# A change to a kernel

A Trainium2 kernel in Tile for eight cores. Each change is traced through the code before it is run; then its result is given, and at the end why.

## The inputs

From the reference program:

~~~python
kernel_name = 'mk_vit_tower_d1_tok_img2048_r4_05d85d'
~~~

The reference program's inputs, by name, type and shape, before any split over the cores:

~~~text
x: bfloat16 [32, 64, 64, 2]
L0_tok_A: bfloat16 [64, 64, 64, 2]
L0_tok_B: bfloat16 [64, 64, 2]
L0_tok_log_dt: bfloat16 [64, 1]
L0_attn_wq: bfloat16 [512, 512]
L0_attn_wk: bfloat16 [512, 512]
L0_attn_wv: bfloat16 [512, 512]
L0_attn_wo: bfloat16 [512, 512]
L0_attn_fq1_w: bfloat16 [32, 32]
L0_attn_fq1_b: bfloat16 [32]
L0_attn_fq2_w: bfloat16 [32, 32]
L0_attn_fq2_b: bfloat16 [32]
L0_attn_fk1_w: bfloat16 [32, 32]
L0_attn_fk1_b: bfloat16 [32]
L0_attn_fk2_w: bfloat16 [32, 32]
L0_attn_fk2_b: bfloat16 [32]
L0_attn_norm_w: bfloat16 [32]
L0_ffn_gate_w: bfloat16 [512, 32]
L0_ffn_w_gate: bfloat16 [32, 512, 192]
L0_ffn_w_up: bfloat16 [32, 512, 192]
L0_ffn_w_down: bfloat16 [32, 192, 512]
~~~

## The kernel

This version passes the check below. Parts that the changes do not touch are left out, as marked.

~~~python
from contextlib import ExitStack
from concourse import bass, mybir
from concourse.masks import make_identity
from concourse.kernels.custom_comms.mesh import tile_mesh_alltoall_device, tile_mesh_allgather_device
F32 = mybir.dt.float32
F32R = mybir.dt.float32r
F16 = mybir.dt.float16
BF = mybir.dt.bfloat16
I32 = mybir.dt.int32
ALU = mybir.AluOpType
AF = mybir.ActivationFunctionType
AX = mybir.AxisListType
PSUM = bass.MemoryType.PSUM
DRAM = bass.MemoryType.DRAM
RG = [list(range(8))]
ALL8 = ("core_a", "core_b", "hbm")
NH = 8
EPS = 1e-5
def input_shard_spec():
    return {
        "x": (None, ALL8, None, None),
        "L0_tok_A": (ALL8, None, None, None),
        "L0_tok_B": (ALL8, None, None),
        "L0_tok_log_dt": (ALL8, None),
    }
def _exp_fp32(nc, pool, out, x, n):
    V = nc.vector
    ki = pool.tile([128, n], I32, name="exp_ki")
    kf = pool.tile([128, n], F32, name="exp_kf")
    r = pool.tile([128, n], F32, name="exp_r")
    q = pool.tile([128, n], F32, name="exp_q")
# ... lines 32 to 39 left out
    r2 = pool.tile([128, n], F32, name="exp_r2")
    q2 = pool.tile([128, n], F32, name="exp_q2")
# ... lines 42 to 51 left out
def kernel(tc, ins, outs):
    nc = tc.nc
    V, S, G, PE = nc.vector, nc.scalar, nc.gpsimd, nc.tensor
    out = outs[0]
    pid = nc.vector.partition_id()
    with (
        tc.tile_pool(name="const", bufs=1) as cp,
        tc.tile_pool(name="attw", bufs=1) as awp,
        tc.tile_pool(name="dram", bufs=1, space=DRAM) as dp,
        tc.tile_pool(name="wts", bufs=7) as wp,
        tc.tile_pool(name="mid", bufs=1) as mp,
    ):
        dt = cp.tile([128, NH], F32, name="dt")
        send = mp.tile([128, 8, 8, 4, 4], F32, name="send")
        recv = mp.tile([128, 8, 8, 4, 4], F32, name="recv")
        wqT = awp.tile([128, 4, 512], BF, name="wqT")
        wkT = awp.tile([128, 4, 512], BF, name="wkT")
        wvT = awp.tile([128, 4, 512], BF, name="wvT")
        woT = awp.tile([128, 4, 4, 128], BF, name="woT")
        fT = awp.tile([128, 4, 128], BF, name="fT")
        fb = awp.tile([128, 4], F32, name="fb")
        fbq = awp.tile([128, 1], F32, name="fbq")
        nw = awp.tile([128, 1], F32, name="nw")
        gw = awp.tile([128, 4, 32], F32, name="gw")
        epst = cp.tile([128, 1], F32, name="epst")
        V.memset(epst[:], EPS)
        warm = cp.tile([128, 1], F32, name="warm")
        S.activation(warm[:], epst[:], AF.Abs_reciprocal_sqrt)
        wz = cp.tile([128, 512], BF, name="wz")
        V.memset(wz[:], 0.0)
        idf = cp.tile([128, 128], F32, name="idf")
        idb = cp.tile([128, 128], BF, name="idb")
        make_identity(nc, idb[:])
        make_identity(nc, idf[:])
        id16 = cp.tile([128, 128], F16, name="id16")
        G.tensor_copy(id16[:], idf[:])
        id2 = cp.tile([128, 128], F16, name="id2")
        G.tensor_scalar(id2[:], idf[:], 2.0, None, ALU.mult)
        idn = cp.tile([128, 128], F16, name="idn")
        G.tensor_scalar(idn[:], idf[:], -1.0, None, ALU.mult)
        with tc.tile_pool(name="ssm", bufs=1) as sp:
            ldt = sp.tile([128, NH], BF, name="ldt")
            nc.sync.dma_start(out=ldt[:], in_=ins["L0_tok_log_dt"].rearrange("h o -> o h").to_broadcast([128, NH]))
            a_raw = sp.tile([128, NH, 64, 2], BF, name="a_raw")
# ... lines 96 to 98 left out
            b_raw = sp.tile([8, 64, 2], BF, name="b_raw")
            nc.scalar.dma_start(out=b_raw[:], in_=ins["L0_tok_B"][:, :, :])
            c_raw = sp.tile([128, 2, 64, 2], BF, name="c_raw")
# ... lines 102 to 105 left out
            wo_nat = sp.tile([128, 4, 512], BF, name="wo_nat")
            for nm in ("wq", "wk", "wv"):
                wnat[nm] = sp.tile([128, 4, 512], BF, name=nm + "_nat")
                nc.sync.dma_start(out=wnat[nm][:], in_=ins["L0_attn_" + nm].rearrange("(c p) d -> p c d", p=128))
            nc.sync.dma_start(out=wo_nat[:], in_=ins["L0_attn_wo"].rearrange("(p b) d -> p b d", b=4))
            f_nat = sp.tile([32, 4, 32], BF, name="f_nat")
            fb_raw = sp.tile([32, 4], BF, name="fb_raw")
            nw_raw = sp.tile([32, 1], BF, name="nw_raw")
# ... lines 114 to 117 left out
            gw_raw = sp.tile([128, 4, 32], BF, name="gw_raw")
            nc.sync.dma_start(out=gw_raw[:], in_=ins["L0_ffn_gate_w"].rearrange("(p b) e -> p b e", b=4))
            GR = range(2)
            def t16(nm, g, bufs=1):
                return sp.tile([128, 4, 128], F16, name=f"{nm}{g}", bufs=bufs)
            Bm = [sp.tile([128, 4, 128], BF, name=f"Bm{g}") for g in GR]
            BT = [sp.tile([128, 4, 128], BF, name=f"BT{g}") for g in GR]
# ... lines 125 to 130 left out
            ldf = sp.tile([128, NH], F32, name="ldf")
            V.tensor_copy(ldf[:], ldt[:])
            _exp_fp32(nc, sp, dt[:], ldf[:], NH)
            hf = sp.tile([128, NH], F32, name="hf")
            V.tensor_scalar(hf[:], dt[:], 0.5, None, ALU.mult)
            h2f = sp.tile([128, NH], F32, name="h2f")
            V.tensor_tensor(h2f[:], hf[:], hf[:], ALU.mult)
            h3f = sp.tile([128, NH], F32, name="h3f")
            V.tensor_tensor(h3f[:], h2f[:], hf[:], ALU.mult)
            h4f = sp.tile([128, NH], F32, name="h4f")
            V.tensor_tensor(h4f[:], h2f[:], h2f[:], ALU.mult)
            with tc.tile_pool(name="ps_s", bufs=1, space=PSUM) as pp:
                pa = [pp.tile([128, 4, 128], F32, name=f"pa{g}") for g in GR]
                pb = [pp.tile([128, 4, 128], F32, name=f"pb{g}") for g in GR]
                pc = [pp.tile([128, 4, 128], F32, name=f"pc{g}") for g in GR]
                trp = pp.tile([128, 8, 128], BF, name="trp")
                smp = pp.tile([128, 2, 256], F32, name="smp")
                def half(t):
                    return t[:].rearrange("p a b -> p (a b)")[:, 0:256].rearrange("p (h m) -> p h m", m=64)
                def bch(t, g):
                    return t[:, 4 * g:4 * g + 4].unsqueeze(2).to_broadcast([128, 4, 128])
                def keep_warm(ps, n):
                    for _ in range(n):
                        PE.matmul(ps, wz[:, 0:128], wz[:])
# ... lines 155 to 161 left out
                for g in GR:
# ... lines 163 to 168 left out
                    S.copy(b2t[:], pb[g][:])
                    B2.append(b2)
                    B2T.append(b2t)
                    hi_, p0, p1t = t16("HI", g), t16("P0", g), t16("P1T", g)
                    h2i = t16("H2I", g)
# ... lines 174 to 178 left out
                    V.tensor_tensor(p1t[:], p0[:], h2i[:], ALU.add)
                    HI.append(hi_)
                    P1T.append(p1t)
                R2, Q, QT = [], [], []
                for g in GR:
                    for j in range(4):
                        PE.matmul(pa[g][:, j, :], B2T[g][:, j, :], B2[g][:, j, :])
                    for j in range(4):
                        PE.matmul(pb[g][:, j, :], id16[:], id16[:], start=True, stop=False)
                        PE.matmul(pb[g][:, j, :], HI[g][:, j, :], BT[g][:, j, :], start=False, stop=False)
                        PE.matmul(pb[g][:, j, :], B2[g][:, j, :], P1T[g][:, j, :], start=False, stop=True)
                    for j in range(4):
                        PE.matmul(pc[g][:, j, :], id16[:], id16[:], start=True, stop=False)
                        PE.matmul(pc[g][:, j, :], HI[g][:, j, :], Bm[g][:, j, :], start=False, stop=False)
                        PE.matmul(pc[g][:, j, :], P1T[g][:, j, :], B2[g][:, j, :], start=False, stop=True)
                    r2, q, qt = t16("R2", g), t16("Q", g), t16("QT", g)
                    V.tensor_tensor(r2[:], pa[g][:], bch(h4f, g), ALU.mult)
                    S.copy(qt[:], pb[g][:])
                    S.copy(q[:], pc[g][:])
                    R2.append(r2)
                    Q.append(q)
                    QT.append(qt)
                for g in GR:
                    nth, ntl = t16("NTh", g), t16("NTl", g)
                    ntf = sp.tile([128, 4, 128], F32, name=f"NTf{g}")
# ... lines 204 to 207 left out
                    G.tensor_tensor(ntl[:], ntf[:], nth[:], ALU.subtract)
                    NTh.append(nth)
                    NTl.append(ntl)
                X, XT = [], []
                for g in GR:
                    for j in range(4):
                        PE.matmul(pa[g][:, j, :], id16[:], Q[g][:, j, :], start=True, stop=False)
                        PE.matmul(pa[g][:, j, :], QT[g][:, j, :], R2[g][:, j, :], start=False, stop=True)
                    for j in range(4):
                        PE.matmul(pb[g][:, j, :], id16[:], QT[g][:, j, :], start=True, stop=False)
                        PE.matmul(pb[g][:, j, :], R2[g][:, j, :], QT[g][:, j, :], start=False, stop=True)
                    x_, xt_ = t16("X", g), t16("XT", g)
                    S.copy(x_[:], pa[g][:])
                    V.tensor_copy(xt_[:], pb[g][:])
                    X.append(x_)
                    XT.append(xt_)
                Res = []
                for g in GR:
                    for j in range(4):
                        o = pc[g][:, j, :]
                        PE.matmul(o, id16[:], id16[:], start=True, stop=False)
                        PE.matmul(o, idn[:], X[g][:, j, :], start=False, stop=False)
                        PE.matmul(o, NTh[g][:, j, :], X[g][:, j, :], start=False, stop=False)
                        PE.matmul(o, NTl[g][:, j, :], X[g][:, j, :], start=False, stop=True)
                    r_ = t16("Res", g)
                    S.activation(r_[:], pc[g][:], AF.Copy, scale=2.0)
                    Res.append(r_)
                D1T = []
                for g in GR:
# ... lines 237 to 239 left out
                    S.activation(d_[:], pa[g][:], AF.Copy, scale=0.5)
                    D1T.append(d_)
                def evac_embed(ps, nm, g):
                    hi, lo = t16(nm + "h", g, 2), t16(nm + "l", g, 2)
                    L, R = slice(0, 64), slice(64, 128)
                    S.copy(hi[:, :, L], ps)
                    V.tensor_tensor(lo[:, :, L], ps, hi[:, :, L], ALU.subtract)
                    V.tensor_scalar(hi[L, :, R], hi[R, :, L], -1.0, None, ALU.mult)
                    G.tensor_copy(hi[R, :, R], hi[L, :, L])
                    S.activation(lo[L, :, R], lo[R, :, L], AF.Copy, scale=-1.0)
                    G.tensor_copy(lo[R, :, R], lo[L, :, L])
                    return hi, lo
                Ah, Al, Th, Tl = [None] * 2, [None] * 2, [None] * 2, [None] * 2
                L = slice(0, 64)
                for g in GR:
                    psA, psT = half(pc[g]), half(pb[g])
                    for j in range(4):
                        PE.matmul(psT[:, j, :], X[g][:, j, :], id2[:, L], start=True, stop=False)
                        PE.matmul(psT[:, j, :], idn[:], id16[:, L], start=False, stop=False)
                        PE.matmul(psT[:, j, :], Res[g][:, j, :], XT[g][:, j, L], start=False, stop=False)
                        PE.matmul(psT[:, j, :], Res[g][:, j, :], D1T[g][:, j, L], start=False, stop=True)
                    for j in range(4):
                        PE.matmul(psA[:, j, :], id2[:], X[g][:, j, L], start=True, stop=False)
                        PE.matmul(psA[:, j, :], idn[:], id16[:, L], start=False, stop=False)
                        PE.matmul(psA[:, j, :], XT[g][:, j, :], Res[g][:, j, L], start=False, stop=False)
                        PE.matmul(psA[:, j, :], D1T[g][:, j, :], Res[g][:, j, L], start=False, stop=True)
                    Th[g], Tl[g] = evac_embed(psT, "T", g)
                    Ah[g], Al[g] = evac_embed(psA, "A", g)
                bde = sp.tile([8, 2, 64], BF, name="bde")
                cde = sp.tile([128, 2, 2, 64], BF, name="cde")
                bv = sp.tile([128, NH], F16, name="bv")
                Yh = [sp.tile([128, 4, 8, 4, 4], F16, name=f"Yh{g}") for g in GR]
                Yl = [sp.tile([128, 4, 8, 4, 4], F16, name=f"Yl{g}") for g in GR]
# ... lines 273 to 287 left out
                def x_init(g, t_h, t_l):
                    xp = pc[g][:].rearrange("p a b -> p (a b)")[:, 0:4]
                    for j in range(4):
                        b_ = bv[:, 4 * g + j:4 * g + j + 1]
                        PE.matmul(xp[:, j:j + 1], t_h[:, j, :], b_, start=True, stop=False)
                        PE.matmul(xp[:, j:j + 1], t_l[:, j, :], b_, start=False, stop=False)
                        PE.matmul(xp[:, j:j + 1], id16[:], b_, start=False, stop=True)
                    x0 = sp.tile([128, 4], F32, name=f"x0{g}")
                    V.tensor_tensor(x0[:], xp, hf[:, 4 * g:4 * g + 4], ALU.mult)
                    V.tensor_copy(Xch[g][:, :, 0], x0[:])
                    V.tensor_tensor(Xcl[g][:, :, 0], x0[:], Xch[g][:, :, 0], ALU.subtract)
                def y_step(src, dst, A_h, A_l, g):
                    yp = smp[:, g, :].rearrange("p (b h m) -> p b h m", b=2, h=4)
                    for k, b in enumerate(src):
                        for j in range(4):
                            o = yp[:, k, j, :].rearrange("p (r c) -> p r c", r=8)
                            PE.matmul(o, A_h[:, j, :], Yh[g][:, j, :, b, :], start=True, stop=False)
                            PE.matmul(o, A_l[:, j, :], Yh[g][:, j, :, b, :], start=False, stop=False)
                            PE.matmul(o, A_h[:, j, :], Yl[g][:, j, :, b, :], start=False, stop=True)
                    for k, b in enumerate(dst):
                        o = yp[:, k].rearrange("p h (r c) -> p h r c", r=8)
                        S.copy(Yh[g][:, :, :, b, :], o)
                        V.tensor_tensor(Yl[g][:, :, :, b, :], o, Yh[g][:, :, :, b, :], ALU.subtract)
                def x_step(s0, n, d0, T_h, T_l, g):
                    xp = pc[g][:].rearrange("p a b -> p (a b)")[:, 0:128].rearrange("p (h m) -> p h m", h=4)
                    for j in range(4):
                        o = xp[:, j, 0:n]
                        PE.matmul(o, T_h[:, j, :], Xch[g][:, j, s0:s0 + n], start=True, stop=False)
                        PE.matmul(o, T_h[:, j, :], Xcl[g][:, j, s0:s0 + n], start=False, stop=False)
                        PE.matmul(o, T_l[:, j, :], Xch[g][:, j, s0:s0 + n], start=False, stop=True)
                    S.copy(Xch[g][:, :, d0:d0 + n], xp[:, :, 0:n])
                    V.tensor_tensor(Xcl[g][:, :, d0:d0 + n], xp[:, :, 0:n], Xch[g][:, :, d0:d0 + n], ALU.subtract)
                def square(g, want_a=True):
                    psA, psT = half(pa[g]), half(pb[g])
                    ah, al, th, tl = Ah[g], Al[g], Th[g], Tl[g]
# ... lines 323 to 335 left out
                    if want_a:
                        Ah[g], Al[g] = evac_embed(psA, "A", g)
                    return ah, al, th, tl
                def transpose_w(nm, b2):
                    dst = {"wq": wqT, "wk": wkT, "wv": wvT}[nm]
                    src = wnat[nm]
                    for b in (2 * b2, 2 * b2 + 1):
                        for dc in range(4):
                            PE.transpose(trp[:, (b % 2) * 4 + dc, :], src[:, dc, b::4], idb[:])
                    S.copy(dst[:, 2 * b2, :], trp[:, 0:4, :].rearrange("p a d -> p (a d)"))
                    V.tensor_copy(dst[:, 2 * b2 + 1, :], trp[:, 4:8, :].rearrange("p a d -> p (a d)"))
                def prep_f():
                    G.memset(fT[:], 0.0)
                    fps = trp[:].rearrange("p a d -> p (a d)")
                    for i in range(4):
                        PE.transpose(fps[0:32, i * 32:i * 32 + 32], f_nat[:, i, :], idb[0:32, 0:32])
                    for g in range(4):
                        P = slice(32 * g, 32 * g + 32)
                        V.tensor_copy(fT[P, :, P], fps[0:32, 0:128].rearrange("p (i d) -> p i d", i=4))
                        G.tensor_copy(fb[P, :], fb_raw[:])
                        G.tensor_copy(nw[P, :], nw_raw[:])
                    G.tensor_copy(gw[:], gw_raw[:])
                    G.tensor_scalar(fbq[:], fb[:, 0:1], 32 ** -0.5, None, ALU.mult)
                prep_bc()
                for s in range(7):
                    for g in GR:
# ... lines 362 to 365 left out
                        elif s == 1:
                            y_step((0, 1), (2, 3), ah, al, g)
                        else:
                            n = 1 << (s - 2)
                            x_step(0, n, n, th, tl, g)
# ... lines 371 to 377 left out
                for g in GR:
                    for j in range(4):
                        ps = pa[g][:, j, :]
                        yh = Yh[g][:, j].rearrange("p r b c -> p (r b c)")
                        yl = Yl[g][:, j].rearrange("p r b c -> p (r b c)")
                        PE.matmul(ps, Xch[g][:, j, :], yh, start=True, stop=False)
                        PE.matmul(ps, Xch[g][:, j, :], yl, start=False, stop=False)
                        last_k = PE.matmul(ps, Xcl[g][:, j, :], yh, start=False, stop=True)
                    for q in range(2):
                        h = 4 * g + 2 * q
                        src = pa[g][:, 2 * q:2 * q + 2, :].rearrange("p h (r x) -> p h r x", r=8)
                        dst = send[:, :, h:h + 2].rearrange("p r h b c -> p h r (b c)")
                        if q:
                            last_v = V.tensor_copy(dst, src)
                        else:
                            last_s = S.copy(dst, src)
                tile_mesh_alltoall_device(
                    tc, recv[:].rearrange("p s h b c -> p s (h b c)"), send[:].rearrange("p r h b c -> p r (h b c)"),
                    replica_groups=RG)
                with tc.issue_after(last_k.ins), tc.issue_after(last_s.ins), tc.issue_after(last_v.ins):
                    flat = "p a d -> p (a d)"
                    tr = [trp[:].rearrange(flat)] + [x[:].rearrange(flat).bitcast(BF) for x in (pc[0], pb[0], pb[1])]
                    for b2 in range(2):
                        for b in range(2):
                            for dc in range(4):
                                o = (4 * b + dc) * 128
                                PE.transpose(tr[b2][:, o:o + 128], wnat["wv"][:, dc, 2 * b2 + b::4], idb[:])
                        (V.tensor_copy if b2 else S.copy)(wvT[:, 2 * b2:2 * b2 + 2, :].rearrange("p b d -> p (b d)"), tr[b2])
                    for b2 in range(2):
                        for b in range(2):
                            for g in range(4):
                                o = (4 * b + g) * 128
                                PE.transpose(tr[2 + b2][:, o:o + 128], wo_nat[:, 2 * b2 + b, g * 128:g * 128 + 128], idb[:])
                        (V.tensor_copy if b2 else S.copy)(
                            woT[:, 2 * b2:2 * b2 + 2].rearrange("p b g d -> p (b g d)"), tr[2 + b2])
                    keep_warm(smp[:].rearrange("p a b -> p (a b)"), 4)
        onef = cp.tile([128, 128], F32, name="onef")
        G.memset(onef[:], 1.0)
        onem = cp.tile([128, 128], F32, name="onem")
        G.memset(onem[:], 1.0 / 512.0)
        oner = cp.tile([128, 128], F32R, name="oner")
        G.tensor_copy(oner[:], onem[:])
        oneh = cp.tile([128, 2], F32, name="oneh")
        G.memset(oneh[:], 0.5 / 128.0)
        oneb = cp.tile([128, 128], BF, name="oneb")
        G.tensor_copy(oneb[:], onef[:])
        trif = cp.tile([128, 128], F32, name="trif")
        G.affine_select(out=trif[:], in_=onef[:], compare_op=ALU.is_gt, fill=0.0, base=0,
                        pattern=[[1, 128]], channel_multiplier=-1)
        trib = cp.tile([128, 128], BF, name="trib")
        G.tensor_copy(trib[:], trif[:])
        mask = cp.tile([128, 64], F32, name="mask")
        for hb in range(2):
            G.affine_select(out=mask[hb * 64:hb * 64 + 64, :], in_=onef[hb * 64:hb * 64 + 64, 0:64],
                            compare_op=ALU.is_ge, fill=0.0, base=0, pattern=[[1, 64]], channel_multiplier=-1)
        blkf = cp.tile([128, 128], F32, name="blkf")
        G.memset(blkf[:], 0.0)
        for g in range(4):
            G.memset(blkf[32 * g:32 * g + 32, 32 * g:32 * g + 32], 1.0 / 32.0)
        blkr = cp.tile([128, 128], F32R, name="blkr")
        G.tensor_copy(blkr[:], blkf[:])
        ltt = cp.tile([128, 8, 8], F32, name="ltt")
        G.memset(ltt[:], 0.0)
        for r in range(1, 8):
            G.memset(ltt[:, r, 0:r], 1.0)
        ltm = cp.tile([128, 8], F32, name="ltm")
        V.tensor_copy(ltm[:], ltt[:].rearrange("p r s -> p (r s)")[:, bass.ds(pid * 8, 8)])
        def load_pair(j):
            g_ = wp.tile([128, 2, 4, 192], BF, name="wg")
            u_ = wp.tile([128, 2, 4, 192], BF, name="wu")
            d_ = wp.tile([128, 3, 512], BF, name="wd")
            e2 = slice(2 * j, 2 * j + 2)
            nc.sync.dma_start(out=g_[:], in_=ins["L0_ffn_w_gate"][e2].rearrange("e (p k) i -> p e k i", k=4))
            nc.sync.dma_start(out=u_[:], in_=ins["L0_ffn_w_up"][e2].rearrange("e (p k) i -> p e k i", k=4))
            wd = ins["L0_ffn_w_down"]
            nc.sync.dma_start(out=d_[:, 0:2, :], in_=wd[e2, 0:128, :].rearrange("e p d -> p e d"))
            for e in range(2):
                nc.sync.dma_start(out=d_[64 * e:64 * e + 64, 2, :], in_=wd[2 * j + e, 128:192, :])
            w3 = wp.tile([128, 2, 4, 128], BF, name="w3")
            for i, w_ in enumerate((g_, u_)):
                G.tensor_copy(w3[:, i].rearrange("p k (e c) -> p k e c", e=2), w_[:, :, :, 128:192].rearrange("p e k c -> p k e c"))
            return g_, u_, d_, w3
        def rv(t, b0, b1):
            return recv[:].rearrange("p s h b c -> p b c (s h)")[:, b0:b1, 2 * t:2 * t + 2, :]
        h2 = [mp.tile([128, 4, 128], F32, name=f"h2_{t}") for t in range(2)]
        h2b = [mp.tile([128, 4, 128], F16, name=f"h2b_{t}") for t in range(2)]
        xb = mp.tile([128, 4, 256], BF, name="xb")
        lg = mp.tile([128, 2, 32], F32, name="lg")
        rsh = mp.tile([128, 2], F32, name="rsh")
        top = mp.tile([128, 2, 8], F32, name="top")
        rep = mp.tile([128, 2, 32], F32, name="rep")
        nmax = mp.tile([128, 2], F32, name="nmax")
        wt = mp.tile([128, 2, 32], F32, name="wt")
        inn = mp.tile([128, 2, 32], F32, name="inn")
        mb = mp.tile([128, 2, 32], BF, name="mb")
        wsum = mp.tile([128, 2], F32, name="wsum")
        cnt = mp.tile([128, 32], F32, name="cnt")
        call = mp.tile([128, 8, 32], F32, name="call")
        base = mp.tile([128, 32], F32, name="base")
        cl = mp.tile([128, 32, 8], F32, name="cl")
        pos = mp.tile([128, 2, 32], F32, name="pos")
        wtb = mp.tile([128, 2, 32], BF, name="wtb")
        wT = mp.tile([32, 256], BF, name="wT")
        ex = mp.tile([128, 2, 32], F32, name="ex")
        EARLY = 5
        SPLIT = 5
        HOLD = 7
        TT = (slice(0, 128), slice(128, 256))
        ALLT = slice(0, 256)
        with (
            tc.tile_pool(name="moe0", bufs=1) as ep0,
            tc.tile_pool(name="ps_f", bufs=2, space=PSUM) as pf,
            ExitStack() as stack,
        ):
# ... lines 492 to 494 left out
            def gate_up_mm(j, T):
                if j not in weights:
                    weights[j] = load_pair(j)
                wg_, wu_, _, w3_ = weights[j]
                n = T.stop - T.start
                for ch in range(3):
                    gu = cur_pf[turn[0] % len(cur_pf)].tile([128, 2, 256], F32, name="gu")
                    turn[0] += 1
                    for i, ww in enumerate((wg_, wu_)):
                        for b in range(4):
                            st = dict(start=b == 0, stop=b == 3)
                            w_ = ww[:, ch, b, 0:128] if ch < 2 else w3_[:, i, b, :]
                            PE.matmul(gu[:, i, 0:n], w_, xb[:, b, T], **st)
                    yield ch, gu[:, :, 0:n]
            early = {}
            with tc.tile_pool(name="att", bufs=1) as ap, tc.tile_pool(name="ps_w", bufs=6, space=PSUM) as pw:
                def ln1_mean(t):
                    lnp = pw.tile([128, 512], F32, name="w")
                    mean = lnp[:, 0:128].rearrange("p (c i) -> p c i", c=2)
                    for b in range(4):
                        PE.matmul(mean, onem[:], rv(t, b, b + 1)[:, 0], start=b == 0, stop=b == 3)
                    xc = ap.tile([128, 4, 128], F32, name="xc", bufs=2)
                    x2 = ap.tile([128, 4, 128], F32R, name="x2", bufs=2)
                    for q in range(2):
                        B = slice(2 * q, 2 * q + 2)
                        V.tensor_tensor(xc[:, B].rearrange("p b (c i) -> p b c i", c=2), rv(t, 2 * q, 2 * q + 2),
                                        mean.unsqueeze(1).to_broadcast([128, 2, 2, 64]), ALU.subtract)
                        S.activation(x2[:, B], xc[:, B], AF.Square)
                    return xc, x2
                def ln1_norm(xc, x2):
                    lnp = pw.tile([128, 512], F32, name="w")
                    for b in range(4):
                        PE.matmul(lnp[:, 0:128], oner[:], x2[:, b], start=b == 0, stop=b == 3)
                    rs = ap.tile([128, 128], F32, name="rs", bufs=2)
                    S.activation(rs[:], lnp[:, 0:128], AF.Abs_reciprocal_sqrt, bias=epst[:])
                    xn = ap.tile([128, 4, 128], F32, name="xn", bufs=2)
                    xh = ap.tile([128, 4, 128], BF, name="xh", bufs=2)
                    xl = ap.tile([128, 4, 128], BF, name="xl", bufs=2)
                    for q in range(2):
                        B = slice(2 * q, 2 * q + 2)
                        V.tensor_tensor(xn[:, B], xc[:, B], rs[:].unsqueeze(1).to_broadcast([128, 2, 128]), ALU.mult)
                        S.copy(xh[:, B], xn[:, B])
                    for q in range(2):
                        B = slice(2 * q, 2 * q + 2)
                        V.tensor_tensor(xl[:, B], xn[:, B], xh[:, B], ALU.subtract)
                    return xh, xl
                def proj(wT, xh, xl):
                    ps = pw.tile([128, 512], F32, name="w")
                    for i, x_ in enumerate((xh, xl)):
                        for b in range(4):
                            for g in range(4):
                                PE.matmul(ps[:, g * 128:g * 128 + 128], wT[:, b, g * 128:g * 128 + 128], x_[:, b],
                                          start=i + b + g == 0, stop=i + b + g == 7)
                    qh = ap.tile([128, 512], BF, name="qh", bufs=2)
                    ql = ap.tile([128, 512], BF, name="ql", bufs=2)
                    S.copy(qh[:], ps[:])
                    V.tensor_tensor(ql[:], ps[:], qh[:], ALU.subtract)
                    return qh, ql
                def fmap(i0, qh, ql):
                    p1 = pw.tile([128, 512], F32, name="w")
                    p2 = pw.tile([128, 512], F32, name="w")
                    for i, pt in ((i0, p1), (i0 + 1, p2)):
                        PE.matmul(pt[:], fT[:, i, :], qh[:], start=True, stop=False)
                        PE.matmul(pt[:], fT[:, i, :], ql[:], start=False, stop=True)
                    q1 = ap.tile([128, 512], F32, name="q1", bufs=2)
                    if i0 == 0:
                        S.activation(q1[:], p1[:], AF.Identity, bias=fbq[:], scale=32 ** -0.5)
                    else:
                        S.activation(q1[:], p1[:], AF.Identity, bias=fb[:, i0:i0 + 1])
                    fin = ap.tile([128, 4, 128], F32, name=f"fin{i0}", bufs=2)
                    V.scalar_tensor_tensor(fin[:].rearrange("p a b -> p (a b)"), p2[:],
                                           fb[:, i0 + 1:i0 + 2], q1[:], ALU.add, ALU.mult)
                    return fin
                def vproj(xh, xl):
                    ps = pw.tile([128, 512], F32, name="w")
                    for b in range(4):
                        PE.matmul(ps[:], xh[:, b], wvT[:, b, :], start=b == 0, stop=False)
                    for b in range(4):
                        PE.matmul(ps[:], xl[:, b], wvT[:, b, :], start=False, stop=b == 3)
                    v = ap.tile([128, 512], F32, name="v", bufs=2)
                    S.copy(v[:], ps[:])
                    return v
                def warm_up(n):
                    wps = pw.tile([128, 512], F32, name="w")
                    for _ in range(n):
                        PE.matmul(wps[:], wz[:, 0:128], wz[:])
                def scores(qf, kf):
                    sm = ap.tile([128, 4, 4, 64], F32, name="sm", bufs=2)
                    sps = [pw.tile([128, 512], F32, name="w") for i in range(4)]
# ... lines 584 to 590 left out
                    for r in range(4):
                        V.tensor_tensor(sm[:, r], sps[r], mask[:].unsqueeze(1).to_broadcast([128, 4, 64]), ALU.mult)
                    return sm
                def attend(sm, v, pool_, tag):
                    ops = [pool_.tile([128, 512], F32, name=tag) for i in range(2)]
                    ops = [x[:, 0:256].rearrange("p (g i) -> p g i", g=4) for x in ops]
                    for g in range(4):
                        for r in range(4):
                            hd = (g * 4 + r) * 32
                            for bb in range(2):
                                P = slice(64 * bb, 64 * bb + 64)
                                PE.matmul(ops[bb][32 * r:32 * r + 32, g, :], v[P, hd:hd + 32], sm[P, r, g, :])
                    o2s = []
                    for bb in range(2):
                        o2 = ap.tile([128, 256], F32R, name="o2", bufs=4)
                        S.activation(o2[:], ops[bb].rearrange("p g i -> p (g i)"), AF.Square)
                        o2s.append(o2)
                    return ops, o2s
                def rms(ops, o2s):
                    msp = pw.tile([128, 512], F32, name="w")
                    for bb in range(2):
                        PE.matmul(msp[:, 256 * bb:256 * bb + 256], blkr[:], o2s[bb][:])
                    rr = ap.tile([128, 2, 4, 64], F32, name="rr", bufs=2)
                    S.activation(rr[:].rearrange("p b g i -> p (b g i)"), msp[:], AF.Abs_reciprocal_sqrt, bias=epst[:])
                    onh = ap.tile([128, 4, 2, 64], F16, name="onh", bufs=2)
                    onl = ap.tile([128, 4, 2, 64], F16, name="onl", bufs=2)
                    on = ap.tile([128, 4, 2, 64], F32, name="on", bufs=2)
# ... lines 618 to 620 left out
                    for bb in range(2):
                        V.tensor_tensor(onl[:, :, bb, :], on[:, :, bb, :], onh[:, :, bb, :], ALU.subtract)
                    return onh, onl
                def wo_res(t, onh, onl):
                    wps = pw.tile([128, 512], F32, name="w")
                    for i, o_ in enumerate((onh, onl)):
                        for b in range(4):
                            for g in range(4):
# ... lines 629 to 636 left out
                def ln2_mean(t):
                    stp = pw.tile([128, 512], F32, name="w")
                    mean = stp[:, 0:128]
                    for b in range(4):
                        PE.matmul(mean, onem[:], h2[t][:, b], start=b == 0, stop=b == 3)
                    xf = ap.tile([128, 4, 128], F32, name="xf", bufs=2)
                    y2 = ap.tile([128, 4, 128], F32R, name="y2", bufs=2)
                    for q in range(2):
                        B = slice(2 * q, 2 * q + 2)
                        V.tensor_tensor(xf[:, B], h2[t][:, B], mean.unsqueeze(1).to_broadcast([128, 2, 128]), ALU.subtract)
                        S.activation(y2[:, B], xf[:, B], AF.Square)
                    return xf, y2
                def ln2_norm(t, xf, y2, busy=lambda n: None):
                    stp = pw.tile([128, 512], F32, name="w")
# ... lines 651 to 655 left out
                    rs2 = ap.tile([128, 128], F32, name="rs2", bufs=2)
                    S.activation(rs2[:], var, AF.Abs_reciprocal_sqrt, bias=epst[:])
                    busy(3)
                    V.tensor_copy(lg[:, t, :], lgp)
                    V.max(top[:, t, :], lg[:, t, :])
                    V.match_replace(rep[:, t, :], top[:, t, :], lg[:, t, :], -3.0e38)
                    V.tensor_tensor(mb[:, t, :], rep[:, t, :], lg[:, t, :], ALU.not_equal)
                    V.tensor_tensor(xb[:, :, TT[t]], xf[:], rs2[:].unsqueeze(1).to_broadcast([128, 4, 128]), ALU.mult)
                    PE.matmul(vT, rs2[:], oneh[:])
                    V.tensor_copy(rsh[:, t:t + 1], vT[:, 0:1])
                    V.tensor_scalar(nmax[:, t:t + 1], top[:, t, 0:1], rsh[:, t:t + 1], -1.0, ALU.mult, ALU.mult)
                def gate_a():
                    gpt = pw.tile([128, 512], F32, name="w")
                    gps = gpt[:, 0:128].rearrange("p (a e) -> p a e", a=4)
                    PE.matmul(gps[:, 2, :], oneb[:], mb[:, 0, :], start=True, stop=False)
                    PE.matmul(gps[:, 2, :], oneb[:], mb[:, 1, :], start=False, stop=True)
                    PE.matmul(gps[:, 0, :], trib[:], mb[:, 0, :])
                    PE.matmul(gps[:, 1, :], trib[:], mb[:, 1, :], start=True, stop=False)
                    PE.matmul(gps[:, 1, :], oneb[:], mb[:, 0, :], start=False, stop=True)
                    V.tensor_copy(cnt[:], gps[:, 2, :])
                    V.tensor_copy(inn[:], gps[:, 0:2, :])
# ... lines 677 to 687 left out
                        V.tensor_scalar(wt[:, t, :], wt[:, t, :], wsum[:, t:t + 1], None, ALU.mult)
                def gate_b():
                    V.tensor_tensor(cl[:], call[:].rearrange("p r e -> p e r"),
                                    ltm[:].unsqueeze(1).to_broadcast([128, 32, 8]), ALU.mult)
                    V.tensor_reduce(base[:], cl[:], AX.X, ALU.add)
                    V.tensor_tensor(pos[:], inn[:], base[:].unsqueeze(1).to_broadcast([128, 2, 32]), ALU.add)
                    V.scalar_tensor_tensor(wtb[:], pos[:], 1024.0, wt[:], ALU.is_lt, ALU.mult)
                def gate_c():
                    wtt = pw.tile([128, 512], F32, name="w")
                    wtp = wtt[:].bitcast(BF)[0:32, 0:256]
                    for t in range(2):
                        PE.transpose(wtp[:, 128 * t:128 * t + 128], wtb[:, t, :], idb[:])
                    V.tensor_copy(wT[:], wtp)
                with tc.manual_schedule(engines={mybir.EngineType.PE, mybir.EngineType.DVE, mybir.EngineType.Activation}):
                    c0 = ln1_mean(0)
                    warm_up(2)
                    x0 = ln1_norm(*c0)
                    c1 = ln1_mean(1)
                    warm_up(1)
                    q0 = proj(wqT, *x0)
                    x1 = ln1_norm(*c1)
                    k0 = proj(wkT, *x0)
                    v0 = vproj(*x0)
                    qf0 = fmap(0, *q0)
                    kf0 = fmap(2, *k0)
                    q1 = proj(wqT, *x1)
                    sm0 = scores(qf0, kf0)
                    k1 = proj(wkT, *x1)
                    a0 = attend(sm0, v0, pf, "gu")
                    v1 = vproj(*x1)
                    on0 = rms(*a0)
                    qf1 = fmap(0, *q1)
                    kf1 = fmap(2, *k1)
                    wo_res(0, *on0)
                    sm1 = scores(qf1, kf1)
                    dummy = pf.tile([128, 2, 256], F32, name="gu")
                    def busy(n):
                        for _ in range(n):
                            PE.matmul(dummy[:].rearrange("p a b -> p (a b)"), wz[:, 0:128], wz[:])
# ... lines 727 to 731 left out
                    def early_chunks():
                        for j in range(EARLY):
                            gs = ep0.tile([128, 3, 2, 128], BF, name="gs", bufs=EARLY)
                            early[j] = gs
                            for ch, gu in gate_up_mm(j, TT[0]):
                                (V.tensor_copy if ch == 1 else S.copy)(gs[:, ch], gu)
                                yield
                    chunks = early_chunks()
                    def fill(n):
                        for _ in range(n):
                            next(chunks, None)
# ... lines 743 to 757 left out
            ep = stack.enter_context(tc.tile_pool(name="moe", bufs=1))
            wbA = ep.tile([128, 32, 256], BF, name="wbA")
            wbM = ep.tile([128, 16, 256], BF, name="wbM")
            wdr = dp.tile([32, 256], BF, name="wdr")
            with (
                tc.tile_pool(name="ps_acc", bufs=1, space=PSUM) as accp,
                tc.tile_pool(name="ps_f2", bufs=3, space=PSUM) as pf2,
            ):
                H0, H1 = slice(0, 256), slice(256, 512)
                acc = [[(slice(0, 512), accp.tile([128, 512], F32, name="acc0"))],
                       [(H0, accp.tile([128, 256], F32, name="acc1a")), (H1, accp.tile([128, 256], F32, name="acc1b"))]]
                cur_pf = [pf2]
                def send_w():
                    nc.sync.dma_start(out=wdr[:], in_=wT[:])
                    for q in range(2):
                        d = load_w(q)
                    return d
                def load_w(q):
                    nc.sync.dma_start(out=wbA[:, 8 * q:8 * q + 8, :],
                                      in_=wdr[8 * q:8 * q + 8, :].unsqueeze(0).to_broadcast([128, 8, 256]))
                    for e in range(2):
                        d = nc.sync.dma_start(
                            out=wbM[64 * e:64 * e + 64, 4 * q:4 * q + 4, :],
                            in_=wdr[8 * q + e:8 * q + 8:2, :].unsqueeze(0).to_broadcast([64, 4, 256]))
                    return d
                def gate_up(j, T):
                    n = T.stop - T.start
                    res = []
                    for ch, gu in gate_up_mm(j, T):
                        sg = ep.tile([128, n], BF, name=f"sg{n}", bufs=3)
                        S.activation(sg[:], gu[:, 0, :], AF.Silu)
                        a0 = ep.tile([128, n], BF, name=f"a0{n}", bufs=3 * (2 * EARLY if n == 128 else 4))
                        V.tensor_tensor(a0[:], sg[:], gu[:, 1, :], ALU.mult)
                        res.append(a0[:])
                    return res
                def early_act(j):
                    gs = early[j]
                    sg = ep.tile([128, 3, 128], BF, name="sge", bufs=2)
                    S.activation(sg[:], gs[:, :, 0, :], AF.Silu)
                    a0 = ep.tile([128, 3, 128], BF, name="a0e", bufs=EARLY)
                    V.tensor_tensor(a0[:], sg[:], gs[:, :, 1, :], ALU.mult)
                    return [a0[:, ch] for ch in range(3)]
                def weigh(j, T, a0s):
                    n = T.stop - T.start
                    acts = []
                    for ch in range(3):
                        a_ = ep.tile([128, n], BF, name=f"act{n}", bufs=6 + 3 * (HOLD - SPLIT) if n == 256 else 6 + 3 * SPLIT)
                        wsel = wbM[:, j, T] if ch == 2 else wbA[:, 2 * j + ch, T]
                        V.tensor_tensor(a_[:], a0s[ch], wsel, ALU.mult)
                        acts.append(a_)
                    return acts
                def down(j, T, acts, skip_b=False, only_b=False, last=False):
                    n = T.stop - T.start
                    for ch in range(3):
                        for q in range(n // 128):
                            t = T.start // 128 + q
                            for k, (cols, ac) in enumerate(acc[t]):
                                if (t, k) == (1, 1) and not skip_b or (t, k) != (1, 1) and not only_b:
                                    PE.matmul(ac[:], acts[ch][:, q * 128:q * 128 + 128], weights[j][2][:, ch, cols],
                                              start=False, stop=last and ch == 2)
                def emit(t, k):
                    cols, ac = acc[t][k]
                    n = cols.stop - cols.start
                    o_sb = ep.tile([128, n], BF, name=f"o_sb{t}_{cols.start}")
                    S.copy(o_sb[:, 0:n // 2], ac[:, 0:n // 2])
                    V.tensor_copy(o_sb[:, n // 2:n], ac[:, n // 2:n])
                    ot = ep.tile([128, 8, n], BF, name=f"o_all{t}_{cols.start}")
                    tile_mesh_allgather_device(tc, ot[:], o_sb[:], "R p f -> S p R f", replica_groups=RG)
                    nc.sync.dma_start(
                        out=out.rearrange("c h l -> (c h) l").rearrange("(r t p) l -> p r t l", r=8, t=2)[:, :, t, cols],
                        in_=ot[:])
                pend = []
                last_d = send_w()
                for t in range(2):
                    for b in range(4):
                        for cols, ac in acc[t]:
                            P = slice(cols.start // 4, cols.stop // 4)
                            PE.matmul(ac[:, b::4], h2b[t][:, b, :], id16[:, P], start=b == 0, stop=False)
                cur_pf[:] = [pf2, pf, pf2, pf, pf2]
                turn[0] = 0
                order = stack.enter_context(ExitStack())
                order.enter_context(tc.issue_after(last_d.ins))
                for j in range(EARLY):
                    pend.append((j, TT[0], early_act(j)))
                    pend.append((j, TT[1], gate_up(j, TT[1])))
                jobs = [(j, ALLT) for j in range(EARLY, 16 - SPLIT)]
                jobs += [(j, TT[t]) for t in range(2) for j in range(16 - SPLIT, 16)]
                held = []
                def drain_one():
                    pj, pT, a0s = pend.pop(0)
                    acts = weigh(pj, pT, a0s)
                    hold = pj >= 16 - HOLD and pT != TT[0]
                    if hold:
                        held.append((pj, pT, acts))
                    down(pj, pT, acts, skip_b=hold, last=pj == 15)
                    if pj == 15:
                        emit(*((0, 0) if pT == TT[0] else (1, 0)))
                for n, (j, T) in enumerate(jobs):
                    pend.append((j, T, gate_up(j, T)))
                    if j in (7, 8) and T == ALLT:
                        load_w(j - 5)
                    if n >= 1:
                        for _ in range(2 if n < EARLY + 2 else 9):
                            if len(pend) > 2:
                                drain_one()
                while pend:
                    drain_one()
                for pj, pT, acts in held:
                    down(pj, pT, acts, only_b=True, last=pj == 15)
                emit(1, 1)
~~~

## The check

Each version is built for the chip and then run in the instruction-level simulator with its race detector on. The run must end, and the outputs must be finite and agree with the reference within bounds. A version can fail by a data race, a semaphore race, a deadlock, NaN or inf, wrong values, a read of memory that it has not written, or a refusal by the build. The simulator fills memory that was never written with NaN and refuses most reads of bytes that still belong to an earlier tile. Tile gives a tile its slot at its first write; tiles of one tag take their slots in the order in which the code first writes them, while other ready work may be reordered; a deadlock over slots is found when the kernel is built.

## Change 1, to the kernel above

~~~diff
--- before.py
+++ after.py
@@ -442,6 +442,7 @@
             G.memset(ltt[:, r, 0:r], 1.0)
         ltm = cp.tile([128, 8], F32, name="ltm")
         V.tensor_copy(ltm[:], ltt[:].rearrange("p r s -> p (r s)")[:, bass.ds(pid * 8, 8)])
+        second_half = []
         def load_pair(j):
             g_ = wp.tile([128, 2, 4, 192], BF, name="wg")
             u_ = wp.tile([128, 2, 4, 192], BF, name="wu")
@@ -454,8 +455,10 @@
             for e in range(2):
                 nc.sync.dma_start(out=d_[64 * e:64 * e + 64, 2, :], in_=wd[2 * j + e, 128:192, :])
             w3 = wp.tile([128, 2, 4, 128], BF, name="w3")
-            for i, w_ in enumerate((g_, u_)):
-                G.tensor_copy(w3[:, i].rearrange("p k (e c) -> p k e c", e=2), w_[:, :, :, 128:192].rearrange("p e k c -> p k e c"))
+            with tc.issue_after(second_half[0].ins):
+                for i, w_ in enumerate((g_, u_)):
+                    G.tensor_copy(w3[:, i].rearrange("p k (e c) -> p k e c", e=2),
+                                  w_[:, :, :, 128:192].rearrange("p e k c -> p k e c"))
             return g_, u_, d_, w3
         def rv(t, b0, b1):
             return recv[:].rearrange("p s h b c -> p b c (s h)")[:, b0:b1, 2 * t:2 * t + 2, :]
@@ -700,6 +703,8 @@
                     V.tensor_copy(wT[:], wtp)
                 with tc.manual_schedule(engines={mybir.EngineType.PE, mybir.EngineType.DVE, mybir.EngineType.Activation}):
                     c0 = ln1_mean(0)
+                    mark = ap.tile([128, 1], F32, name="mark")
+                    second_half.append(G.tensor_copy(mark[:], c0[0][:, 0, 0:1]))
                     warm_up(2)
                     x0 = ln1_norm(*c0)
                     c1 = ln1_mean(1)
@@ -786,7 +791,7 @@
                     for ch, gu in gate_up_mm(j, T):
                         sg = ep.tile([128, n], BF, name=f"sg{n}", bufs=3)
                         S.activation(sg[:], gu[:, 0, :], AF.Silu)
-                        a0 = ep.tile([128, n], BF, name=f"a0{n}", bufs=3 * (2 * EARLY if n == 128 else 4))
+                        a0 = ep.tile([128, n], BF, name=f"a0{n}", bufs=3 * (2 * EARLY if n == 128 else 5))
                         V.tensor_tensor(a0[:], sg[:], gu[:, 1, :], ALU.mult)
                         res.append(a0[:])
                     return res
@@ -837,31 +842,37 @@
                 turn[0] = 0
                 order = stack.enter_context(ExitStack())
                 order.enter_context(tc.issue_after(last_d.ins))
-                for j in range(EARLY):
-                    pend.append((j, TT[0], early_act(j)))
-                    pend.append((j, TT[1], gate_up(j, TT[1])))
                 jobs = [(j, ALLT) for j in range(EARLY, 16 - SPLIT)]
                 jobs += [(j, TT[t]) for t in range(2) for j in range(16 - SPLIT, 16)]
                 held = []
-                def drain_one():
-                    pj, pT, a0s = pend.pop(0)
-                    acts = weigh(pj, pT, a0s)
-                    hold = pj >= 16 - HOLD and pT != TT[0]
-                    if hold:
-                        held.append((pj, pT, acts))
-                    down(pj, pT, acts, skip_b=hold, last=pj == 15)
-                    if pj == 15:
-                        emit(*((0, 0) if pT == TT[0] else (1, 0)))
-                for n, (j, T) in enumerate(jobs):
-                    pend.append((j, T, gate_up(j, T)))
-                    if j in (7, 8) and T == ALLT:
-                        load_w(j - 5)
-                    if n >= 1:
-                        for _ in range(2 if n < EARLY + 2 else 9):
-                            if len(pend) > 2:
-                                drain_one()
-                while pend:
-                    drain_one()
-                for pj, pT, acts in held:
-                    down(pj, pT, acts, only_b=True, last=pj == 15)
-                emit(1, 1)
+                def drain(n):
+                    ready = []
+                    for _ in range(n):
+                        if pend:
+                            pj, pT, a0s = pend.pop(0)
+                            acts = weigh(pj, pT, a0s)
+                            ready.append((pj, pT, acts))
+                    return ready
+                def finish(ready):
+                    for pj, pT, acts in ready:
+                        hold = pj >= 16 - HOLD and pT != TT[0]
+                        if hold:
+                            held.append((pj, pT, acts))
+                        down(pj, pT, acts, skip_b=hold, last=pj == 15)
+                        if pj == 15:
+                            emit(*((0, 0) if pT == TT[0] else (1, 0)))
+                with tc.manual_schedule(engines={mybir.EngineType.PE, mybir.EngineType.DVE, mybir.EngineType.Activation}):
+                    for j in range(EARLY):
+                        pend.append((j, TT[0], early_act(j)))
+                        pend.append((j, TT[1], gate_up(j, TT[1])))
+                    for n, (j, T) in enumerate(jobs):
+                        ready = drain(0 if n == 0 else 3 if n < 4 else max(0, len(pend) - 1))
+                        pend.append((j, T, gate_up(j, T)))
+                        if j in (7, 8) and T == ALLT:
+                            load_w(j - 5)
+                        finish(ready)
+                    while pend:
+                        finish(drain(1))
+                    for pj, pT, acts in held:
+                        down(pj, pT, acts, only_b=True, last=pj == 15)
+                    emit(1, 1)
~~~

### Trace

1. The hunks, in order.
   - `second_half = []`: a Python list made before `load_pair`.
   - `load_pair`: both `G.tensor_copy` writes of `w3` now sit under `tc.issue_after(second_half[0].ins)`.
   - First manual block: new tile `mark` [128,1] F32 in pool `att`, written by `G.tensor_copy(mark[:], c0[0][:, 0, 0:1])`, whose instruction fills the list.
   - `gate_up`: tag `a0256` goes from 12 to 15 slots of 512 bytes.
   - Tail: `drain_one` becomes `drain` (weigh) and `finish` (down, emit). Weighing comes before the job's `gate_up` and the down matmuls after it, all in a manual schedule for PE, DVE and Activation.

2. The list: is it filled before `second_half[0]` is evaluated? The printed caller of `load_pair` is `gate_up_mm`, under `if j not in weights`. Its first printed use is the generator `early_chunks`, defined far below `c0 = ln1_mean(0)`; a generator body runs only on `next`. The append directly follows `c0`. Lines 492 to 494 are left out; the printed code uses three names from there, `weights`, `turn` and `cur_pf`. No printed line calls `load_pair` earlier.

3. The `mark` copy: `c0[0]` is `xc`, [128,4,128] F32 in SBUF, so `[:, 0, 0:1]` is [128,1]. The Trainium skill bars GpSimd only from PSUM, and both operands are SBUF. Who writes the bytes? `V.tensor_tensor(xc[:, B]...)` with q=0 covers blocks 0 and 1 over all 128 columns. Tile sees that read-after-write and places the wait. `xc` has two slots and two uses, so the extra reader blocks no allocation.

4. Can the NoSync edge close a cycle? `mark` needs `xc`, hence `recv` and the mean matmuls; none reads `w3`. The `w3` copies come behind `mark` on the same engine, and their PE readers stand later than `ln1_mean(0)` in PE order. The weight DMAs are on sync and get no edge from this block. The edge runs one way, from attention to weights.

5. Tail, first trips. Initial `pend` holds (0,T0),(0,T1)…(4,T0),(4,T1): 10 entries, with 5 `a0e` tiles in 5 slots and 15 of 30 `a0128`. `jobs` has 6 ALLT (5..10), 5 T0 and 5 T1 (11..15).
   - n=0, j=5: nothing drained; `pend` 11, three `a0256`.
   - n=1, j=6: drains 0T0, 0T1, 1T0; nine `act128`; `pend` 9.
   - n=2, j=7: drains 1T1, 2T0, 2T1; `pend` 7.
   - n=3, j=8: drains 3T0, 3T1, 4T0; `pend` 5, twelve `a0256` live.

6. Middle trips.
   - n=4, j=9: drains 4 = 4T1, 5A, 6A, 7A, so nine `act256` of 12 slots. The nine `a0256` of 5 to 7 have their last read in these weighs, before job 9 asks for three. Twelve slots would already serve; fifteen is slack.
   - n=5, j=10: drains 8A; `act256` tiles 10 to 12.
   - n=6: 9A takes tiles 13 to 15, in the slots of 5A, whose downs ended trip 4.
   - n=7: 10A takes the slots of 6A. Held from here: 6 `act256` tiles. No further ALLT weigh follows.

7. Weights, 7 slots, now that PE order is fixed: does any `gate_up` wait for a down that stands after it?
   - 7 replaces 0: downs of 0 finished in trip 1, job 7 is trip 2.
   - 8 replaces 1: 1T1 in trip 2, job in trip 3.
   - 9 replaces 2: trip 2 against 4.
   - 10 replaces 3: trip 3 against 5.
   - 11 replaces 4: 4T1 in trip 4 against 6.
   - 12, 13, 14 replace 5, 6, 7: trip 4 against 7, 8, 9.
   - 15 replaces 8: trip 5 against 10.

   Held weights are 9 to 15, exactly 7, and nothing is loaded after 15. No allocation points forward in program order.

8. Last trips. At n=12, 15T0 is drained; its down follows `gate_up(12,T1)`, then `emit(0,0)`. At n=13..15, 11T1, 12T1 and 13T1 are drained and held; the while loop takes 14T1 and 15T1. `act128` totals 60 in 21 slots: number 60 needs number 39 free, and the first 45 are never held. `a0128` totals 45 in 30 slots, each read at its weigh. `sg` and `gu` tiles are read in the chunk that makes them, so their slots turn over in program order.

9. Accumulation. Every `down` has start=False onto `acc` banks opened by the `h2b` matmuls. acc0 gets stop at 15T0, after all other T0 and ALLT work. acc1a stops at 15T1. acc1b gets j 0..8 in `finish` and 9..15 from `held`, each once. Banks: 3 acc + 3 `pf2` + 2 `pf` = 8. The `emit` readers follow the stop matmuls, and S against V on one bank is serialised by Tile.

10. Does a weigh read unloaded weights-of-tokens? `load_w(0)` and `(1)` cover j 0..7, before the block. `load_w(2)` is traced at n=2 and first needed by 8A at n=5. `load_w(3)` is traced at n=3 and first needed by 12T0 at n=9. The writes precede the reads in the trace, so Tile orders them.

11. Space with `ep` open, small tiles rounded to 32 bytes: const 6816, attw 18016, mid 21152, wts 7×11264 = 78848, moe0 7680. Pool `moe`: wbA and wbM 24576, sg 2304, a0256 7680, a0128 7680, sge and a0e 5376, act 11520, o_sb 2048, o_all 16384, together 77568. Total 210080 against about 208 KiB; growth 1536, remaining about 2,700. The printed tiles fit. With `att` the printed sum is about 204200, of which `mark` is at most 32.

12. The allgather inside a manual block: its body is not printed. All cores run the same order and each writes its `o_sb` before its gather, so no printed wait faces backwards. Parts of `gate_a`, `rms`, `scores` and lines 743 to 757 are unseen and unchanged.

13. Weighing: the riskiest access is the reuse of weight slots under a fixed PE order, closed by `finish(ready)` putting each old pair's last down at least one trip before its replacement's `gate_up`. Remaining risks are an unseen early `load_pair` and the margin of about 2,700 bytes. No printed line leads to a failure, so the forecast is a pass.

Verdict before the run: it passes the check (chance of passing: 84 in 100).

### Result

The version passed the check.

## Why change 1 passed

A near version deadlocked:

~~~text
concourse.bass_interp.DeadlockException: Deadlock detected!
Tile a0256_3083 (needed by I-3084, InstTensorTensor from kernel.py::795) is waiting for a slot of tag 'a0256' (without tag= or offset=, a tile's tag is its name) of pool 'moe' (bufs=12); all of that tag's slots are held by a0256_2802, a0256_2815, a0256_2828, a0256_2864, a0256_2877, a0256_2890, a0256_2935, a0256_2948, a0256_2961, a0256_3009, a0256_3022, a0256_3035.
Tile sg256_3176 (needed by I-3177, InstActivation from kernel.py::793) is waiting for a slot of tag 'sg256' (without tag= or offset=, a tile's tag is its name) of pool 'moe' (bufs=3); all of that tag's slots are held by sg256_3081, sg256_3094, sg256_3107.
[cut]
~~~

From that version to this one:

~~~diff
--- before.py
+++ after.py
@@ -792,5 +792,5 @@
                         sg = ep.tile([128, n], BF, name=f"sg{n}", bufs=3)
                         S.activation(sg[:], gu[:, 0, :], AF.Silu)
-                        a0 = ep.tile([128, n], BF, name=f"a0{n}", bufs=3 * (2 * EARLY if n == 128 else 4))
+                        a0 = ep.tile([128, n], BF, name=f"a0{n}", bufs=3 * (2 * EARLY if n == 128 else 5))
                         V.tensor_tensor(a0[:], sg[:], gu[:, 1, :], ALU.mult)
                         res.append(a0[:])
@@ -867,5 +867,5 @@
                         pend.append((j, TT[1], gate_up(j, TT[1])))
                     for n, (j, T) in enumerate(jobs):
-                        ready = drain(0 if n == 0 else 2 if n < 5 else max(0, len(pend) - 1))
+                        ready = drain(0 if n == 0 else 3 if n < 4 else max(0, len(pend) - 1))
                         pend.append((j, T, gate_up(j, T)))
                         if j in (7, 8) and T == ALLT:
~~~

The easiest place to break is tag `a0256` in the tail, where the manual schedule keeps DVE in written order: a slot is freed only by the multiplies in `weigh`, which must stand before the `gate_up` that wants it.

The passing line is `3 if n < 4 else max(0, len(pend) - 1)`. Pend goes 11, 9, 7, 5, so at n=4, j=9, `drain` weighs 4T1, 5A, 6A and 7A before `gate_up(9)`. At most 12 `a0256` tiles are live.

The near version's `2 if n < 5` gives pend 11, 10, 9, 8. At n=4 it weighs only 3T0 and 3T1; pairs 5 to 8 hold all 12 slots. The first multiply of pair 9 asks for the thirteenth, and the weighs that would free one stand behind it on DVE. The message shows this: `a0256_3083`, `bufs=12`, twelve holders. The `sg256` line follows, since pair 9's three `sg256` tiles wait for that multiply.

By hand count either edited line alone would do (not run): 15 slots also hold pair 9, and the next trip weighs 5A to 8A. The kernel before had 12 slots and, in written order, at least as large a backlog of `a0256` tiles (pairs 5 to 8 unweighed when pair 9 asks, 5 to 9 when pair 10 asks), but no manual schedule in the tail, so later weighs could run early.

The rule on slots comes from the stated check and the message; the order comes from the code.

On a chip. No chip run of this version is shown, and a pass in the simulator leaves that open.

The trace in hindsight. The forecast was right. Step 6 decided it: nine `a0256` tiles get their last read at n=4 before pair 9 asks for three, and twelve slots serve. The counts in steps 5 to 8 and the byte sums in step 11 recount to the same values: 210080 used, about 2,700 left. Step 13 named weight-slot reuse as the riskiest access, while the near run broke on `a0256`, which step 6 had closed. Step 12 rested on the unprinted body of the allgather. The result settles, for the build and simulator, the small space margin and the gather inside the manual block.

To carry over. When a tail that queues tiles and drains them later is put under a manual schedule, count per trip the live tiles of each tag, and check that the reads freeing a slot are written on that engine before the next write that needs it.
